# A change to a kernel

A Trainium2 kernel in raw Bass. Each change is traced through the code before it is run; then its result is given, and at the end why.

## The inputs

From the reference program:

~~~python
kernel_name = 'mk_adaln_ffn_d1_seqx_r8_489a11'
~~~

The reference program's inputs, by name, type and shape:

~~~text
x: float32 [8, 128, 256]
cond_2048: float32 [8, 256]
L0_cond_ada_w: float32 [256, 1536]
L0_cond_ada_b: float32 [1536]
L0_cond_qkv_w: float32 [256, 6144]
L0_cond_qkv_b: float32 [6144]
L0_cond_out_w: float32 [2048, 256]
L0_cond_out_b: float32 [256]
L0_cond_ffn_w1: float32 [256, 1024]
L0_cond_ffn_b1: float32 [1024]
L0_cond_ffn_w2: float32 [1024, 256]
L0_cond_ffn_b2: float32 [256]
L0_ffn_W_fc: float32 [1024, 256]
L0_ffn_W_proj: float32 [256, 1024]
~~~

## The kernel

This version passes the check below. Parts that the changes do not touch are left out, as marked.

~~~python
from contextlib import ExitStack
import concourse.bass as bass
from concourse import mybir
F32 = mybir.dt.float32
F32R = mybir.dt.float32r
BF16 = mybir.dt.bfloat16
ALU = mybir.AluOpType
ACT = mybir.ActivationFunctionType
AX = mybir.AxisListType
P = 128
B = 8
D = 256
KD = D // P
H = 16
HG = 4
NG = H // HG
SQ = 4
NQ = B // SQ
TQ = SQ * P
HID = 1024
NC = HID // P
UG = NQ * HG
NU = NG * UG
GROUP = 64
SCALE = float(P) ** -0.5
LN_EPS = 1e-6
RMS_EPS = 2.0 ** -23
CLIP = 172 * 2.0 ** -34
HALF_UP = 257.0 / 512.0
SHIFT1, SCALE1, GATE1, SHIFT2, SCALE2, GATE2 = (KD * n for n in range(6))
NA = 6 * KD
QB, KB, VB = NA, NA + H, NA + 2 * H
OB = NA + 3 * H
F1B = OB + KD
F2B = F1B + NC
NBIAS = F2B + KD
BQ, BK, BV, BS, BT, BO, BY = 0, 1, 2, 3, 4, 5, 6
def adaln_block(nc, x, cond, ada_w, ada_b, qkv_w, qkv_b, out_w, out_b, ffn_w1, ffn_b1, ffn_w2, ffn_b2,
                w_fc, w_proj, out):
    ctx = ExitStack()
    with ctx:
        def sb(name, shape, dt=F32):
            return ctx.enter_context(nc.sbuf_tensor(name, shape, dt))
        def sem(name):
            return ctx.enter_context(nc.semaphore(name))
        xt = sb("xt", [P, B, D])
# ... lines 47 to 63 left out
        w2_hi = sb("w2_hi", [P, NC * D], F32R)
        w2_lo = sb("w2_lo", [P, NC * D], F32R)
        v_hi = sb("v_hi", [P, B, HG * P], F32R)
        v_lo = sb("v_lo", [P, B, HG * P], F32R)
        q_hi = sb("q_hi", [P, TQ], F32R)
        q_lo = sb("q_lo", [P, TQ], F32R)
        k_hi = sb("k_hi", [P, TQ], F32R)
        k_lo = sb("k_lo", [P, TQ], F32R)
        prob = sb("prob", [P, 2, SQ, P])
        p_hi = sb("p_hi", [P, TQ], F32R)
        p_lo = sb("p_lo", [P, TQ], F32R)
        o_hi = sb("o_hi", [P, TQ], F32R)
        o_lo = sb("o_lo", [P, TQ], F32R)
        negmax = sb("negmax", [P, 2, SQ])
        nbias = sb("nbias", [P, 2, SQ])
        rowsum = sb("rowsum", [P, 2, SQ])
        rinv = sb("rinv", [P, 2, SQ])
        hbuf = sb("hbuf", [P, 2, TQ])
        PIECE = 2 * D
        NS = 2 * PIECE // GROUP
# ... lines 84 to 92 left out
        bias = sb("bias", [P, NBIAS])
        ada = sb("ada", [P, NA, B])
        ident = sb("ident", [P, P])
# ... lines 96 to 105 left out
        rows = t_up[:, :].bitcast(F32)
        crow, arow, brow = rows[0:B, 0:D], rows[0:NA, D:D + P], rows[0:NBIAS - NA, D + P:D + 2 * P]
        ada_w1 = hbuf[:, :, :]
        ada_w2 = xr[:, :, :].rearrange("p (k a) d -> p k (a d)", k=KD)
        raw_w1 = raw_qk[:, :, :].rearrange("p a b -> p (a b)")
        relu = raw_qk[:, :, :]
        w1T = wqk_hi[:, :, :].rearrange("p a b -> p (a b)")
        w2T = wqk_lo[:, :, :].rearrange("p a b -> p (a b)")
        junk = hbuf
        bank = [ctx.enter_context(nc.psum_tensor(f"bank{n}", [P, TQ], F32)) for n in range(8)]
        cond_in, arow_in, bias_in, ada1_in, ada2_in = (
            sem(n) for n in ("cond_in", "arow_in", "bias_in", "ada1_in", "ada2_in"))
        x_in = [sem(f"x{n}_in") for n in range(NQ)]
        wqk_in, wv_in, wo_in, tern_in = sem("wqk_in"), sem("wv_in"), sem("wo_in"), sem("tern_in")
        w1_in, w2_in, out_done_dma = sem("w1_in"), sem("w2_in"), sem("out_stored")
        zeroed, ident_set, half_set = sem("zeroed"), sem("ident_set"), sem("half_set")
        small_t, small_cp = sem("small_t"), sem("small_cp")
        ada_mm, ada_ready, ada_sum = sem("ada_mm"), sem("ada_ready"), sem("ada_sum")
        st_done, mv_done, ve_done, rstd_done, xn_done, xt_done = (
            sem(n) for n in ("st_done", "mv_done", "ve_done", "rstd_done", "xn_done", "xt_done"))
        mod_a, mod_d, xs_hi, xs_lo = sem("mod_a"), sem("mod_d"), sem("xs_hi"), sem("xs_lo")
        wqk_h, wqk_l, wv_h, wv_l, wo_h, wo_l = (
            sem(n) for n in ("wqk_h", "wqk_l", "wv_h", "wv_l", "wo_h", "wo_l"))
        w1_h, w1_l, w2_h, w2_l = (sem(n) for n in ("w1_h", "w1_l", "w2_h", "w2_l"))
        q_mm, k_mm, s_mm, t_mm, v_mm, pv_mm, out_mm = (
            sem(n) for n in ("q_mm", "k_mm", "s_mm", "t_mm", "v_mm", "pv_mm", "out_mm"))
        q_h, k_h, exp_done, p_h, o_h, v_h = (sem(n) for n in ("q_h", "k_h", "exp_done", "p_h", "o_h", "v_h"))
        max_done, nb_done, rinv_done, q_l, k_l, p_l, o_l, v_l, y_acc = (
            sem(n) for n in ("max_done", "nb_done", "rinv_done", "q_l", "k_l", "p_l", "o_l", "v_l", "y_acc"))
        norm_done = sem("norm_done")
        t_cast, t_summed, t_scaled, t_thrd, t_cmp, t_q, t_done = (
            sem(n) for n in ("t_cast", "t_summed", "t_scaled", "t_thrd", "t_cmp", "t_q", "t_done"))
        gated, gt_mm, xr_done, xrt_mm, xrT_done = (
            sem(n) for n in ("gated", "gt_mm", "xr_done", "xrt_mm", "xrT_done"))
        f1_mm, gelu_done, h_h, h_l, f2_mm, f2_gated, x3_done = (
            sem(n) for n in ("f1_mm", "gelu_done", "h_h", "h_l", "f2_mm", "f2_gated", "x3_done"))
        wt_mm, wt_cp = sem("wt_mm"), sem("wt_cp")
        z_mm, relu_done, sq_done, ssq_done, ht_mm, ht_h, ht_l, y3_mm, fin = (
            sem(n) for n in ("z_mm", "relu_done", "sq_done", "ssq_done", "ht_mm", "ht_h", "ht_l", "y3_mm", "fin"))
        ms_done, me_done, rms_done = sem("ms_done"), sem("me_done"), sem("rms_done")
        block = ctx.enter_context(nc.Block())
        qkv_v = qkv_w.rearrange("(k p) (s g n) -> g s p k n", p=P, s=3, g=NG)
        out_v = out_w.rearrange("(g a p) d -> g p a d", g=NG, a=HG)
        w2_v = ffn_w2.rearrange("(n c p) d -> n p c d", n=2, p=P)
        fc_v = w_fc.rearrange("(g n p) d -> g p n d", g=NG, p=P)
        proj_v = w_proj.rearrange("(m p) (g c) -> g p m c", p=P, g=NG)
        V_AT = {1: (4, 5), 2: (6, 7), 5: (0, 1), 6: (2, 3)}
        W1_AT = {4: (0, 1), 5: (2,), 6: (3,)}
        W2_AT = {2: 0, 3: 1, 6: 2, 7: 3}
        V_FIRST = (BV, BT, BO, BV)
        def v_count(G, j, n):
            return UG * G + SQ + 2 * {1: 0, 2: 1, 5: 2, 6: 3}[j] + n + 1
        def group_units(G, js, last=False):
            for j in js:
                g, jj = (G, j) if j < UG else (G + 1, j - UG)
                vs = V_AT.get(jj, ())
                if last and jj in (5, 6):
                    vs = ()
                yield g, jj, vs, not (last and jj == UG - 1)
        def cols(quad, s=None):
            return slice(quad * TQ, (quad + 1) * TQ) if s is None else slice((quad * SQ + s) * P, (quad * SQ + s + 1) * P)
        @block.sync
        def _(sp):
            sp.dma_start(xt[:, 0:SQ, :], x[0:SQ].rearrange("b t d -> t b d")).then_inc(x_in[0], 16)
            sp.dma_start(crow, cond).then_inc(cond_in, 16)
            sp.dma_start(arow, ada_b.rearrange("(n p) -> n p", p=P)).then_inc(arow_in, 16)
            sp.dma_start(ada_w1, ada_w[:, 0:2 * D].rearrange("(k p) n -> p k n", p=P)).then_inc(ada1_in, 16)
            sp.dma_start(xt[:, SQ:B, :], x[SQ:B].rearrange("b t d -> t b d")).then_inc(x_in[1], 16)
            for s in range(2):
                sp.dma_start(raw_qk[:, s * KD:(s + 1) * KD, :], qkv_v[0, s]).then_inc(wqk_in, 16)
            sp.dma_start(raw_v[:, :, :], qkv_v[0, 2]).then_inc(wv_in, 16)
            for src, at, n in ((qkv_b, QB, 3 * H), (out_b, OB, KD), (ffn_b1, F1B, NC), (ffn_b2, F2B, KD)):
                sp.dma_start(brow[at - NA:at - NA + n, :], src.rearrange("(n p) -> n p", p=P)).then_inc(bias_in, 16)
            sp.dma_start(ada_w2, ada_w[:, 2 * D:6 * D].rearrange("(k p) n -> p k n", p=P)).then_inc(ada2_in, 16)
            sp.dma_start(raw_o[:, :, :], out_v[0]).then_inc(wo_in, 16)
            sp.dma_start(raw_w2[:, :].rearrange("p (c d) -> p c d", c=NC // 2), w2_v[0]).then_inc(w2_in, 16)
            sp.dma_start(t_raw[:, 0, :].rearrange("p (n d) -> p n d", n=2), fc_v[0]).then_inc(tern_in, 16)
            sp.dma_start(t_raw[:, 1, :].rearrange("p (m c) -> p m c", m=2), proj_v[0]).then_inc(tern_in, 16)
            with sp.Fori(0, NG - 1) as G:
                sp.wait_ge(wv_l, KD * G + KD)
                sp.nop(nofuse=True)
                sp.dma_start(raw_v[:, :, :], qkv_v[bass.ds(G + 1, 1), 2].rearrange("a p k n -> p (a k) n")).then_inc(wv_in, 16)
                sp.wait_ge(wqk_l, HG * G + HG)
                sp.nop(nofuse=True)
                for s in range(2):
                    sp.dma_start(raw_qk[:, s * KD:(s + 1) * KD, :],
                                 qkv_v[bass.ds(G + 1, 1), s].rearrange("a p k n -> p (a k) n")).then_inc(wqk_in, 16)
                sp.wait_ge(wo_l, 2 * G + 2)
                sp.nop(nofuse=True)
                sp.dma_start(raw_o[:, :, :], out_v[bass.ds(G + 1, 1)].rearrange("g p a d -> p (g a) d")).then_inc(wo_in, 16)
                sp.wait_ge(t_cast, G + 1)
                sp.nop(nofuse=True)
                sp.dma_start(t_raw[:, 0, :].rearrange("p (n d) -> p n d", n=2),
                             fc_v[bass.ds(G + 1, 1)].rearrange("g p n d -> p (g n) d")).then_inc(tern_in, 16)
                sp.dma_start(t_raw[:, 1, :].rearrange("p (m c) -> p m c", m=2),
                             proj_v[bass.ds(G + 1, 1)].rearrange("g p m c -> p (g m) c")).then_inc(tern_in, 16)
            sp.wait_ge(wqk_l, HG * NG)
            sp.dma_start(raw_w1.rearrange("p (k n) -> p k n", k=KD), ffn_w1.rearrange("(k p) n -> p k n", p=P)).then_inc(w1_in, 16)
            sp.wait_ge(w2_l, 2)
            sp.dma_start(raw_w2[:, :].rearrange("p (c d) -> p c d", c=NC // 2), w2_v[1]).then_inc(w2_in, 16)
            for b in range(B):
                sp.wait_ge(fin, b + 1)
                sp.dma_start(out[b], xr[:, b, :]).then_inc(out_done_dma, 16)
            sp.wait_ge(out_done_dma, 16 * B)
        @block.gpsimd
        def _(pool):
            nc.gpsimd.memset(ident[:, :], 0.0).then_inc(zeroed, 1)
            nc.gpsimd.memset(neg_half[:, :], -0.5).then_inc(half_set, 1)
            pool.wait_ge(zeroed, 1)
            nc.gpsimd.affine_select(out=ident[:, :], in_=ident[:, :], compare_op=ALU.not_equal, fill=1.0,
                                    base=0, pattern=[[-1, P]], channel_multiplier=1).then_inc(ident_set, 1)
            def lo_part(lo, raw, hi, hi_sem, count, lo_sem):
                pool.wait_ge(hi_sem, count)
                nc.gpsimd.tensor_tensor(lo, raw, hi.bitcast(F32), ALU.subtract).then_inc(lo_sem, 1)
            def wv_lo_part(k, count):
                lo_part(wv_lo[:, k, :], raw_v[:, k, :], wv_hi[:, k, :], wv_h, count, wv_l)
            def wqk_lo_part(a, count):
                s = slice(a * P, (a + 1) * P)
                lo_part(wqk_lo[:, :, s], raw_qk[:, :, s], wqk_hi[:, :, s], wqk_h, count, wqk_l)
            def wo_lo_part(n, count):
                s = slice(2 * n, 2 * n + 2)
                lo_part(wo_lo[:, s, :], raw_o[:, s, :], wo_hi[:, s, :], wo_h, count, wo_l)
            def w1_lo_part(n):
                s = slice(n * TQ, (n + 1) * TQ)
                lo_part(w1_lo[:, s], raw_w1[:, s], w1_hi[:, s], w1_h, n + 1, w1_l)
            def w2_lo_part(n):
                s, r = slice(n * TQ, (n + 1) * TQ), slice(n % 2 * TQ, (n % 2 + 1) * TQ)
                lo_part(w2_lo[:, s], raw_w2[:, r], w2_hi[:, s], w2_h, n + 1, w2_l)
# ... lines 234 to 246 left out
            def ternary_signs(G):
                pool.wait_ge(t_cmp, 2 * G + 2)
                nc.gpsimd.tensor_tensor(t_up[:, :], t_up[:, :], t_dn[:, :], ALU.subtract).then_inc(t_q, 1)
# ... lines 250 to 255 left out
            def unit(G, j, last=False):
                normalise(UG * G + j, j)
                if j == 0:
                    wqk_lo_part(3, HG * G + 4)
                if j == 1:
                    wo_lo_part(0, 2 * G + 1)
                if j == 2:
                    wo_lo_part(1, 2 * G + 2)
                if last:
                    if j in W2_AT:
                        w2_lo_part(W2_AT[j])
                    if j in (4, 5, 6):
                        for n in W1_AT[j]:
                            w1_lo_part(n)
                    return
                if j in (3, 4):
                    wv_lo_part(j - 3, KD * G + KD + j - 2)
                if j == 5:
                    wqk_lo_part(0, HG * G + HG + 1)
                    wqk_lo_part(1, HG * G + HG + 2)
                if j == 6:
                    wqk_lo_part(2, HG * G + HG + 3)
# ... lines 278 to 299 left out
            for b in range(B):
# ... lines 301 to 304 left out
                pool.wait_ge(ssq_done, 2 * b + 2)
                nc.gpsimd.tensor_tensor(ms[:, b:b + 1], ssq[:, b, 0:1], ssq[:, b, 1:2], ALU.add).then_inc(ms_done, 1)
                pool.wait_ge(ms_done, b + 1)
                nc.gpsimd.tensor_scalar(ms[:, b:b + 1], ms[:, b:b + 1], 1.0 / HID, RMS_EPS, ALU.mult, ALU.add).then_inc(me_done, 1)
                pool.wait_ge(me_done, b + 1)
                nc.gpsimd.tensor_tensor(rms[:, b:b + 1], ms[:, b:b + 1], neg_half[:, 0:1], ALU.pow).then_inc(rms_done, 1)
        @block.scalar
        def _(act):
            def hi_part(hi, raw, hi_sem):
                nc.scalar.activation(hi, raw, ACT.Copy).then_inc(hi_sem, 1)
            def wv_hi_part(k, loaded):
                act.wait_ge(wv_in, loaded)
                hi_part(wv_hi[:, k, :], raw_v[:, k, :], wv_h)
            def wqk_hi_part(a, loaded):
                act.wait_ge(wqk_in, loaded)
                hi_part(wqk_hi[:, :, a * P:(a + 1) * P], raw_qk[:, :, a * P:(a + 1) * P], wqk_h)
            def wo_hi_part(n, loaded):
                act.wait_ge(wo_in, loaded)
                hi_part(wo_hi[:, 2 * n:2 * n + 2, :], raw_o[:, 2 * n:2 * n + 2, :], wo_h)
            def modulate(e, shift, scale, src):
                quad = e % NQ
                act.wait_ge(xt_done, e + 1)
                act.wait_ge(ada_ready, 1 if e < NQ else 2)
                if e >= 1:
                    act.wait_ge(xs_lo, KD * e)
                for s in range(SQ):
                    b = quad * SQ + s
                    m = nc.scalar.activation(xfull[:, 0, s * P:(s + 1) * P], src[0][:, s * P:(s + 1) * P], ACT.Identity,
                                             bias=ada[:, shift, b:b + 1], scale=ada[:, scale, b:b + 1])
                m.then_inc(mod_a, 1)
                act.wait_ge(mod_a, e + 1)
                hi_part(x_hi[:, 0, cols(quad)], xfull[:, 0, :], xs_hi)
                act.wait_ge(mod_d, e + 1)
                hi_part(x_hi[:, 1, cols(quad)], xfull[:, 1, :], xs_hi)
            def biased_hi(hi, psum, at, ready, count, hi_sem):
                act.wait_ge(ready, count)
                act.nop(nofuse=True)
                nc.scalar.activation(hi[:, :], psum[:, :], ACT.Identity, bias=bias[:, bass.ds(at, 1)]).then_inc(hi_sem, 1)
            def v_hi_part(b, count, src=BV):
                act.wait_ge(v_mm, count)
                hi_part(v_hi[:, b, :], bank[src][:, :], v_h)
            def p_hi_part(i):
                act.wait_ge(t_mm, i + 1)
                hi_part(p_hi[:, :], bank[BT][:, :], p_h)
            def o_hi_part(G, j):
                biased_hi(o_hi, bank[BO], HG * G + VB + j % HG, pv_mm, UG * G + j + 1, o_h)
            def before(G, j):
                return (G, j - 1) if j else (G - 1, UG - 1)
            def unit(G, j, vs, more, last=False):
                i = UG * G + j
                if not (isinstance(i, int) and i == 0):
                    p_hi_part(i - 1)
                act.wait_ge(nb_done, i + 1)
                for s in range(SQ):
                    e = nc.scalar.activation(prob[:, j % 2, s, :], bank[BS][:, s * P:(s + 1) * P], ACT.Exp,
                                             bias=nbias[:, j % 2, s:s + 1], scale=SCALE,
                                             accum_out=rowsum[:, j % 2, s:s + 1])
                e.then_inc(exp_done, 1)
                if j == 0:
                    wqk_hi_part(3, 32 * G + 32)
                if j == 1:
                    wo_hi_part(0, 16 * G + 16)
                if j == 2:
                    wo_hi_part(1, 16 * G + 16)
                if not last:
                    if j == 2:
                        act.wait_ge(tern_in, 32 * G + 32)
                        nc.scalar.activation(t_bf[:, :], t_raw[:, :, :].rearrange("p a b -> p (a b)"), ACT.Copy).then_inc(t_cast, 1)
                    if j in (3, 4):
                        wv_hi_part(j - 3, 16 * G + 32)
                    if j == 5:
                        wqk_hi_part(0, 32 * G + 64)
                        wqk_hi_part(1, 32 * G + 64)
                    if j == 6:
                        wqk_hi_part(2, 32 * G + 64)
                else:
                    if j == 2:
                        act.wait_ge(tern_in, 32 * NG)
                        nc.scalar.activation(t_bf[:, :], t_raw[:, :, :].rearrange("p a b -> p (a b)"), ACT.Copy).then_inc(t_cast, 1)
                    if j in W2_AT:
                        n = W2_AT[j]
                        act.wait_ge(w2_in, 16 * (n // 2 + 1))
                        hi_part(w2_hi[:, n * TQ:(n + 1) * TQ], raw_w2[:, n % 2 * TQ:(n % 2 + 1) * TQ], w2_h)
                    for n in W1_AT.get(j, ()):
                        act.wait_ge(w1_in, 16)
                        s = slice(n * TQ, (n + 1) * TQ)
                        hi_part(w1_hi[:, s], raw_w1[:, s], w1_h)
                if more:
                    G1, j1 = (G, j + 1) if j < UG - 1 else (G + 1, 0)
                    biased_hi(q_hi, bank[BQ], HG * G1 + QB + j1 % HG, q_mm, i + 2, q_h)
                    biased_hi(k_hi, bank[BK], HG * G1 + KB + j1 % HG, k_mm, i + 2, k_h)
                if vs:
                    v_hi_part(vs[0], v_count(G, j, 0))
                if not (isinstance(i, int) and i == 0):
                    o_hi_part(*before(G, j))
                if vs:
                    v_hi_part(vs[1], v_count(G, j, 1))
            wqk_hi_part(0, 32)
            for k in range(KD):
                wv_hi_part(k, 16)
            modulate(0, SHIFT1, SCALE1, bank[0:2])
            wqk_hi_part(1, 32)
            modulate(1, SHIFT1, SCALE1, bank[6:8])
            act.wait_ge(small_cp, 3)
            biased_hi(q_hi, bank[BQ], QB, q_mm, 1, q_h)
            biased_hi(k_hi, bank[BK], KB, k_mm, 1, k_h)
            v_hi_part(0, 1)
            wqk_hi_part(2, 32)
            unit(0, 0, (), True)
            for b in range(1, SQ):
                v_hi_part(b, b + 1, V_FIRST[b])
            unit(0, 1, V_AT[1], True)
            with act.Fori(0, NG - 1) as G:
                for g, j, vs, more in group_units(G, range(2, UG + 2)):
                    unit(g, j, vs, more)
# ... lines 420 to 422 left out
            def copy_xrT(quad):
                act.wait_ge(xrt_mm, quad + 1)
                for c in range(KD):
                    m = nc.scalar.activation(yT[:, c, cols(quad)], bank[2 + c][:, :], ACT.Copy)
                m.then_inc(xrT_done, 1)
            copy_xrT(0)
            modulate(2, SHIFT2, SCALE2, bank[0:2])
            o_hi_part(NG - 1, UG - 1)
            def ffn1_gelu(quad, c):
                n = NC * quad + c
                act.wait_ge(f1_mm, n + 1)
                if n >= 2:
                    act.wait_ge(h_l, n - 1)
                nc.scalar.activation(hbuf[:, n % 2, :], bank[BT + n % 2][:, :], ACT.Gelu,
                                     bias=bias[:, F1B + c:F1B + c + 1]).then_inc(gelu_done, 1)
                act.wait_ge(gelu_done, n + 1)
                hi_part(v_hi[:, c, :], hbuf[:, n % 2, :], h_h)
            def x3_hi(quad):
                for k in range(KD):
                    act.wait_ge(x3_done, KD * quad + k + 1)
                    hi_part(x_hi[:, k, cols(quad)], xfull[:, k, :], xs_hi)
            for c in range(NC):
                ffn1_gelu(0, c)
# ... lines 446 to 463 left out
            def sum_squares(b):
                for n in range(2):
                    act.wait_ge(sq_done, 2 * b + n + 1)
                    if 2 * b + n >= 1:
                        act.wait_ge(ssq_done, 2 * b + n)
                    nc.scalar.activation(junk[:, n, :], relu[:, 2 * (b % 2) + n, :], ACT.Square,
                                         accum_out=ssq[:, b, n:n + 1]).then_inc(ssq_done, 1)
            relu_of(0)
            x3_hi(1)
            for b in range(B):
                if b + 1 < B:
                    relu_of(b + 1)
                sum_squares(b)
                act.wait_ge(ht_mm, b + 1)
                for n in range(2):
                    hi_part(v_hi[:, 2 * (b % 2) + n, :], bank[BT + n][:, :], ht_h)
        @block.vector
        def _(dve):
            nc.vector.memset(yT[:, :, :], 0.0).then_inc(y_acc, 1)
            dve.wait_ge(ident_set, 1)
            nc.vector.tensor_copy(ident_bf[:, :], ident[:, :]).then_inc(ident_set, 1)
            def stats_of(e, src):
                quad = e % NQ
                for s in range(SQ):
                    m = nc.vector.bn_stats(stats[:, e * SQ + s, :], src[:, quad * SQ + s, :])
# ... lines 489 to 506 left out
            def modulate(e, shift, scale, src):
                quad = e % NQ
                dve.wait_ge(xt_done, e + 1)
                dve.wait_ge(ada_ready, 1 if e < NQ else 2)
                if e:
                    dve.wait_ge(xs_lo, KD * e)
                for s in range(SQ):
                    b = quad * SQ + s
                    m = nc.vector.tensor_scalar(xfull[:, 1, s * P:(s + 1) * P], src[1][:, s * P:(s + 1) * P],
                                                ada[:, scale + 1, b:b + 1], ada[:, shift + 1, b:b + 1], ALU.mult, ALU.add)
                m.then_inc(mod_d, 1)
                dve.wait_ge(mod_d, e + 1)
                split_lo(quad, KD * e)
            def split_lo(quad, count):
                for k in range(KD):
                    dve.wait_ge(xs_hi, count + k + 1)
                    nc.vector.tensor_tensor(x_lo[:, k, cols(quad)], xfull[:, k, :], x_hi[:, k, cols(quad)].bitcast(F32),
                                            ALU.subtract).then_inc(xs_lo, 1)
            def biased_lo(lo, psum, at, hi, ready, count, lo_sem):
                dve.wait_ge(ready, count)
                nc.vector.scalar_tensor_tensor(out=lo[:, :], in0=psum[:, :], scalar=bias[:, bass.ds(at, 1)],
                                               in1=hi[:, :].bitcast(F32), op0=ALU.add, op1=ALU.subtract).then_inc(lo_sem, 1)
            def plain_lo(lo, psum, hi, ready, count, lo_sem):
                dve.wait_ge(ready, count)
                nc.vector.tensor_tensor(lo, psum, hi.bitcast(F32), ALU.subtract).then_inc(lo_sem, 1)
            def v_lo_part(b, count, src=BV):
                plain_lo(v_lo[:, b, :], bank[src][:, :], v_hi[:, b, :], v_h, count, v_l)
            def p_lo_part(i):
                plain_lo(p_lo[:, :], bank[BT][:, :], p_hi[:, :], p_h, i + 1, p_l)
            def o_lo_part(G, j):
                biased_lo(o_lo, bank[BO], HG * G + VB + j % HG, o_hi, o_h, UG * G + j + 1, o_l)
            def before(G, j):
                return (G, j - 1) if j else (G - 1, UG - 1)
            def accumulate(i, G, quad, last=False):
                dve.wait_ge(out_mm, i + 1)
                dve.wait_ge(y_acc, NQ * G + quad + 1)
                for c in range(KD):
                    y = yT[:, c, cols(quad)]
                    if last:
                        m = nc.vector.scalar_tensor_tensor(out=y, in0=bank[BY + c][:, :], scalar=bias[:, OB + c:OB + c + 1], in1=y,
                                                           op0=ALU.add, op1=ALU.add)
                    else:
                        m = nc.vector.tensor_tensor(y, bank[BY + c][:, :], y, ALU.add)
                m.then_inc(y_acc, 1)
                if last:
                    dve.wait_ge(y_acc, NQ * G + quad + 2)
                    for c in range(KD):
                        y = yT[:, c, cols(quad)].rearrange("p (s t) -> p s t", s=SQ)
                        m = nc.vector.tensor_tensor(y, y, seq_scale(GATE1 + c, quad), ALU.mult)
                    m.then_inc(gated, 1)
            def seq_scale(chunk, quad):
                return ada[:, chunk, quad * SQ:(quad + 1) * SQ].unsqueeze(2).broadcast_to([P, SQ, P])
            def ternary_scale(G):
                dve.wait_ge(t_cast, G + 1)
                w = t_bf[:, :].rearrange("p (s c) -> p s c", c=GROUP)
                nc.vector.tensor_reduce(t_sum[:, :], w, axis=AX.X, op=ALU.add, apply_absolute_value=True).then_inc(t_summed, 1)
                dve.wait_ge(t_summed, G + 1)
                nc.vector.tensor_scalar(t_scale[:, :], t_sum[:, :], 1.0 / GROUP, CLIP, ALU.mult, ALU.max).then_inc(t_scaled, 1)
                dve.wait_ge(t_scaled, G + 1)
                nc.vector.tensor_scalar(t_thr[:, :], t_scale[:, :], HALF_UP, None, ALU.mult).then_inc(t_thrd, 1)
            def ternary_compare(G, sign):
                dve.wait_ge(t_thrd, G + 1)
# ... lines 569 to 572 left out
            def add_residual(quad):
# ... lines 574 to 579 left out
                dve.wait_ge(xr_done, quad + 1)
            def unit(G, j, vs, more, last=False):
                i = UG * G + j
                first = isinstance(i, int) and i == 0
                dve.wait_ge(s_mm, i + 1)
                nc.vector.tensor_reduce(negmax[:, j % 2, :], bank[BS][:, :].rearrange("p (s t) -> p s t", s=SQ),
                                        axis=AX.X, op=ALU.max, negate=True).then_inc(max_done, 1)
                dve.wait_ge(max_done, i + 1)
                nc.vector.tensor_scalar(nbias[:, j % 2, :], negmax[:, j % 2, :], SCALE, None, ALU.mult).then_inc(nb_done, 1)
                if not first:
                    p_lo_part(i - 1)
                if last and j == UG - 1:
                    add_residual(0)
                dve.wait_ge(exp_done, i + 1)
                nc.vector.reciprocal(rinv[:, j % 2, :], rowsum[:, j % 2, :]).then_inc(rinv_done, 1)
                if j == 4:
                    ternary_scale(G)
                if j in (5, 6):
                    ternary_compare(G, 1 if j == 5 else -1)
                if more:
                    G1, j1 = (G, j + 1) if j < UG - 1 else (G + 1, 0)
                    biased_lo(q_lo, bank[BQ], HG * G1 + QB + j1 % HG, q_hi, q_h, i + 2, q_l)
                    biased_lo(k_lo, bank[BK], HG * G1 + KB + j1 % HG, k_hi, k_h, i + 2, k_l)
                if vs:
                    v_lo_part(vs[0], v_count(G, j, 0))
                if j == 5:
                    accumulate(i - 2, G, 0, last)
                if j == 1 and not (isinstance(G, int) and G == 0):
                    accumulate(i - 2, G - 1, 1)
                if last and j == UG - 1:
                    stats_of(2, xr)
                if not first:
                    o_lo_part(*before(G, j))
                if vs:
                    v_lo_part(vs[1], v_count(G, j, 1))
# ... lines 615 to 655 left out
            def h_lo_part(quad, c):
                n = NC * quad + c
                plain_lo(v_lo[:, c, :], hbuf[:, n % 2, :], v_hi[:, c, :], h_h, n + 1, h_l)
            def x3_steps(quad):
                def gate(c):
                    def step():
                        if c == 0:
                            dve.wait_ge(f2_mm, quad + 1)
                            dve.wait_ge(xs_lo, KD * (4 + quad))
                        nc.vector.scalar_tensor_tensor(
                            out=xfull[:, c, :].rearrange("p (s t) -> p s t", s=SQ), in0=bank[BY + c][:, :].rearrange("p (s t) -> p s t", s=SQ),
                            scalar=bias[:, F2B + c:F2B + c + 1], in1=seq_scale(GATE2 + c, quad),
                            op0=ALU.add, op1=ALU.mult).then_inc(f2_gated, 1)
                    return step
                def residual(c):
                    def step():
                        dve.wait_ge(f2_gated, KD * quad + c + 1)
                        dve.wait_ge(xrT_done, quad + 1)
                        nc.vector.tensor_tensor(xfull[:, c, :], xfull[:, c, :], yT[:, c, cols(quad)], ALU.add).then_inc(x3_done, 1)
                    return step
                return gate(0), gate(1), residual(0), residual(1)
# ... lines 677 to 699 left out
            split_lo(1, KD * 5)
            def finish(b):
                dve.wait_ge(y3_mm, b + 1)
                dve.wait_ge(rms_done, b + 1)
                nc.vector.scalar_tensor_tensor(out=xr[:, b, :], in0=bank[BY + b % 2][:, 0:D], scalar=rms[:, b:b + 1],
                                               in1=xt[:, b, :], op0=ALU.mult, op1=ALU.add).then_inc(fin, 1)
            for b in range(B):
                for n in range(2):
                    p = 2 * (b % 2) + n
                    plain_lo(v_lo[:, p, :], bank[BT + n][:, :], v_hi[:, p, :], ht_h, 2 * b + n + 1, ht_l)
                if b:
                    finish(b - 1)
            finish(B - 1)
        @block.tensor
        def _(pe):
            def split_mm(dst, terms, start=True, stop=True):
                for n, (ah, al, bh, bl) in enumerate(terms):
                    nc.tensor.matmul(dst, ah, bh, start=start and n == 0, stop=False)
                    nc.tensor.matmul(dst, ah, bl, start=False, stop=False)
                    m = nc.tensor.matmul(dst, al, bh, start=False, stop=stop and n == len(terms) - 1)
                return m
            def project(dst, qk, a, quad):
                return split_mm(dst[:, :], [(wqk_hi[:, qk * KD + k, a * P:(a + 1) * P], wqk_lo[:, qk * KD + k, a * P:(a + 1) * P],
                                             x_hi[:, k, cols(quad)], x_lo[:, k, cols(quad)]) for k in range(KD)])
            def qk_products(G, j):
                a, quad = j % HG, j // HG
                pe.wait_ge(wqk_l, HG * G + a + 1)
                project(bank[BQ], 0, a, quad).then_inc(q_mm, 1)
                project(bank[BK], 1, a, quad).then_inc(k_mm, 1)
            def v_block(G, b, count, dst=BV, earlier=1):
                pe.wait_ge(wv_l, KD * G + KD)
                if not (isinstance(count, int) and count <= earlier):
                    pe.wait_ge(v_l, count - earlier)
                split_mm(bank[dst][:, :], [(x_hi[:, k, b * P:(b + 1) * P], x_lo[:, k, b * P:(b + 1) * P],
                                           wv_hi[:, k, :], wv_lo[:, k, :]) for k in range(KD)]).then_inc(v_mm, 1)
            def scores(i, first):
                pe.wait_ge(k_l, i + 1)
                if not first:
                    pe.wait_ge(exp_done, i)
                for s in range(SQ):
                    t = slice(s * P, (s + 1) * P)
                    m = split_mm(bank[BS][:, t], [(q_hi[:, t], q_lo[:, t], k_hi[:, t], k_lo[:, t])])
                m.then_inc(s_mm, 1)
            def transpose_p(i, j):
                pe.wait_ge(norm_done, i + 1)
                for s in range(SQ):
                    m = nc.tensor.transpose(bank[BT][:, s * P:(s + 1) * P], prob[:, j % 2, s, :], ident[:, :])
                m.then_inc(t_mm, 1)
            def pv(G, j):
                a, quad = j % HG, j // HG
                pe.wait_ge(p_l, UG * G + j + 1)
                pe.wait_ge(v_l, UG * G + SQ * (quad + 1))
                for s in range(SQ):
                    b, h, t = quad * SQ + s, slice(a * P, (a + 1) * P), slice(s * P, (s + 1) * P)
                    m = split_mm(bank[BO][:, t], [(v_hi[:, b, h], v_lo[:, b, h], p_hi[:, t], p_lo[:, t])])
                m.then_inc(pv_mm, 1)
            def out_product(G, j):
                a, quad = j % HG, j // HG
                pe.wait_ge(o_l, UG * G + j + 1)
                pe.wait_ge(wo_l, 2 * G + 1 + a // 2)
                if a == 0:
                    pe.wait_ge(y_acc, NQ * G + quad + 1)
                for c in range(KD):
                    m = split_mm(bank[BY + c][:, :], [(wo_hi[:, a, c * P:(c + 1) * P], wo_lo[:, a, c * P:(c + 1) * P],
                                                       o_hi[:, :], o_lo[:, :])], start=a == 0, stop=a == HG - 1)
                m.then_inc(out_mm, 1)
            def before(G, j, n):
                return (G, j - n) if j >= n else (G - 1, UG + j - n)
            def unit(G, j, vs, more, extra=None):
                i = UG * G + j
                known = isinstance(i, int)
                scores(i, known and i == 0)
                if not known or i >= 1:
                    transpose_p(i - 1, (j - 1) % 2)
                if more:
                    qk_products(*((G, j + 1) if j < UG - 1 else (G + 1, 0)))
                if extra:
                    extra()
                VG = G + 1 if j in (5, 6) else G
                if vs:
                    v_block(VG, vs[0], v_count(G, j, 0))
                if not known or i >= 2:
                    out_product(*before(G, j, 2))
                if not known or i >= 1:
                    pv(*before(G, j, 1))
                if vs:
                    v_block(VG, vs[1], v_count(G, j, 1))
            pe.wait_ge(ident_set, 1)
            pe.wait_ge(cond_in, 16)
            for k in range(KD):
                m = nc.tensor.transpose(bank[7][:, k * B:(k + 1) * B], crow[:, k * P:(k + 1) * P], ident[0:B, 0:B])
            m.then_inc(small_t, 1)
            pe.wait_ge(arow_in, 16)
            nc.tensor.transpose(bank[6][:, 0:NA], arow, ident[0:NA, 0:NA]).then_inc(small_t, 1)
            def ada_product(c0, c1, w):
                for c in range(c0, c1):
# ... lines 796 to 799 left out
            def transpose_x(e, dst):
                pe.wait_ge(xn_done, e + 1)
                for k in range(KD):
                    for s in range(SQ):
                        m = nc.tensor.transpose(dst[k][:, s * P:(s + 1) * P], xn[:, s, k * P:(k + 1) * P], ident[:, :])
                m.then_inc(xt_done, 1)
# ... lines 806 to 811 left out
            pe.wait_ge(bias_in, 64)
            nc.tensor.transpose(bank[4][:, 0:NBIAS - NA], brow, ident[0:NBIAS - NA, 0:NBIAS - NA]).then_inc(small_t, 1)
            pe.wait_ge(xs_lo, KD)
            qk_products(0, 0)
            v_block(0, 0, 1)
            pe.wait_ge(ada2_in, 16)
            pe.wait_ge(ada_ready, 1)
            ada_product(GATE1, NA, ada_w2)
            scores(0, True)
            qk_products(0, 1)
            pe.wait_ge(small_cp, 3)
            pe.wait_ge(ada_ready, 2)
            for b in range(1, SQ):
                v_block(0, b, b + 1, V_FIRST[b], 3)
            pe.wait_ge(xs_lo, 2 * KD)
            pe.wait_ge(v_l, 3)
            unit(0, 1, V_AT[1], True)
            with pe.Fori(0, NG - 1) as G:
                for g, j, vs, more in group_units(G, range(2, UG + 2)):
                    unit(g, j, vs, more)
            def transpose_y(quad):
                pe.wait_ge(gated, quad + 1)
                for s in range(SQ):
                    for c in range(KD):
                        m = nc.tensor.transpose(bank[s // 2][:, (s % 2) * D + c * P:(s % 2) * D + (c + 1) * P],
                                                yT[:, c, cols(quad, s)], ident[:, :])
                m.then_inc(gt_mm, 1)
            def transpose_xr(quad):
                pe.wait_ge(xr_done, quad + 1)
                for c in range(KD):
                    for s in range(SQ):
                        m = nc.tensor.transpose(bank[2 + c][:, s * P:(s + 1) * P], xr[:, quad * SQ + s, c * P:(c + 1) * P], ident[:, :])
                m.then_inc(xrt_mm, 1)
            for g, j, vs, more in group_units(NG - 1, range(2, UG), last=True):
                unit(g, j, vs, more, extra=(lambda: transpose_y(0)) if j == UG - 1 else None)
            transpose_p(NU - 1, 1)
            transpose_xr(0)
            out_product(NG - 1, UG - 2)
            pv(NG - 1, UG - 1)
            transpose_x(2, bank[0:2])
            out_product(NG - 1, UG - 1)
            def ffn1(quad, c):
                n = NC * quad + c
                if n >= 2:
                    pe.wait_ge(gelu_done, n - 1)
                split_mm(bank[BT + n % 2][:, :],
                         [(w1_hi[:, k * HID + c * P:k * HID + (c + 1) * P], w1_lo[:, k * HID + c * P:k * HID + (c + 1) * P],
                           x_hi[:, k, cols(quad)], x_lo[:, k, cols(quad)]) for k in range(KD)]).then_inc(f1_mm, 1)
            def ffn2(quad, c):
                for n in range(NC):
                    if c == 0:
                        pe.wait_ge(h_l, NC * quad + n + 1)
                    w = slice(n * D + c * P, n * D + (c + 1) * P)
                    m = split_mm(bank[BY + c][:, :], [(w2_hi[:, w], w2_lo[:, w], v_hi[:, n, :], v_lo[:, n, :])],
                                 start=n == 0, stop=n == NC - 1)
                if c == KD - 1:
                    m.then_inc(f2_mm, 1)
            pe.wait_ge(xs_lo, 3 * KD)
            pe.wait_ge(w1_l, 4)
            pe.wait_ge(o_l, NU)
            for c in range(NC):
                ffn1(0, c)
                if c == 2:
                    transpose_y(1)
            pe.wait_ge(w2_l, 4)
            pe.wait_ge(y_acc, NQ * NG + 1)
            transpose_x(3, bank[0:2])
            pe.wait_ge(xrT_done, 1)
            transpose_xr(1)
            for c in range(KD):
                ffn2(0, c)
            pe.wait_ge(xs_lo, 4 * KD)
            for c in range(NC):
                ffn1(1, c)
            pe.wait_ge(t_done, NG)
            pe.wait_ge(ident_set, 2)
            pe.wait_ge(xrT_done, 2)
# ... lines 889 to 906 left out
            def ternary1(b):
                quad = b // SQ
                if b % SQ == 0:
                    pe.wait_ge(xs_lo, KD * (5 + quad))
                if b >= 2:
                    pe.wait_ge(relu_done, 2 * b - 2)
# ... lines 913 to 916 left out
                        for part in (x_hi, x_lo):
                            m = nc.tensor.matmul(dst[:, :], part[:, k, b * P:(b + 1) * P], w,
                                                 start=k == 0 and part is x_hi, stop=k == KD - 1 and part is x_lo)
                    m.then_inc(z_mm, 1)
            def transpose_h(b):
                pe.wait_ge(sq_done, 2 * b + 2)
                if b:
                    pe.wait_ge(ht_l, 2 * b)
                for c in range(NC):
                    m = nc.tensor.transpose(bank[BT + c // 4][:, (c % 4) * P:(c % 4 + 1) * P],
                                            relu[:, 2 * (b % 2) + c // 4, (c % 4) * P:(c % 4 + 1) * P], ident[:, :])
                m.then_inc(ht_mm, 1)
            def ternary2(b):
                pe.wait_ge(ht_l, 2 * b + 2)
                if b >= 2:
                    pe.wait_ge(fin, b - 1)
                for c in range(NC):
                    for part in (v_hi, v_lo):
                        m = nc.tensor.matmul(bank[BY + b % 2][:, 0:D],
                                             part[:, 2 * (b % 2) + c // 4, (c % 4) * P:(c % 4 + 1) * P], w2T[:, c * D:(c + 1) * D],
                                             start=c == 0 and part is v_hi, stop=c == NC - 1 and part is v_lo)
                m.then_inc(y3_mm, 1)
# ... lines 939 to 947 left out
_INS = ['x', 'cond_2048', 'L0_cond_ada_w', 'L0_cond_ada_b', 'L0_cond_qkv_w', 'L0_cond_qkv_b', 'L0_cond_out_w',
        'L0_cond_out_b', 'L0_cond_ffn_w1', 'L0_cond_ffn_b1', 'L0_cond_ffn_w2', 'L0_cond_ffn_b2',
        'L0_ffn_W_fc', 'L0_ffn_W_proj']
_OUTS = [((8, 128, 256), 'float32')]
def kernel(**inputs):
# ... lines 953 to 958 left out
    for name in _INS:
        a = _np.ascontiguousarray(inputs[name])
        arrays[f"in_{name}_dram"] = a
        args.append(nc.dram_tensor(f"in_{name}_dram", a.shape, _mybir.dt.from_np(a.dtype), kind="ExternalInput").ap())
    for i, (shape, dtype) in enumerate(_OUTS):
        dt = _mybir.dt.from_np(_np.dtype(dtype))
        args.append(nc.dram_tensor(f"out_{i}_dram", shape, dt, kind="ExternalOutput").ap())
# ... lines 966 to 969 left out
~~~

## The check

Each version is built for the chip and then run in the instruction-level simulator with its race detector on. The run must end, and the outputs must be finite and agree with the reference within bounds. A version can fail by a data race, a semaphore race, a deadlock, NaN or inf, wrong values, a read of memory that it has not written, or a refusal by the build. The simulator fills memory that was never written with NaN and refuses most reads of bytes that still belong to an earlier tile.

## Change 1, to the kernel above

~~~diff
--- before.py
+++ after.py
@@ -34,7 +34,7 @@
 F1B = OB + KD
 F2B = F1B + NC
 NBIAS = F2B + KD
-BQ, BK, BV, BS, BT, BO, BY = 0, 1, 2, 3, 4, 5, 6
+BQ, BK, BV, BS, BO, BY = 0, 1, 2, 3, 4, 6
 def adaln_block(nc, x, cond, ada_w, ada_b, qkv_w, qkv_b, out_w, out_b, ffn_w1, ffn_b1, ffn_w2, ffn_b2,
                 w_fc, w_proj, out):
     ctx = ExitStack()
@@ -70,8 +70,7 @@
         k_hi = sb("k_hi", [P, TQ], F32R)
         k_lo = sb("k_lo", [P, TQ], F32R)
         prob = sb("prob", [P, 2, SQ, P])
-        p_hi = sb("p_hi", [P, TQ], F32R)
-        p_lo = sb("p_lo", [P, TQ], F32R)
+        p_split = sb("p_split", [P, SQ, 2, P], F32R)
         o_hi = sb("o_hi", [P, TQ], F32R)
         o_lo = sb("o_lo", [P, TQ], F32R)
         negmax = sb("negmax", [P, 2, SQ])
@@ -112,7 +111,12 @@
         w1T = wqk_hi[:, :, :].rearrange("p a b -> p (a b)")
         w2T = wqk_lo[:, :, :].rearrange("p a b -> p (a b)")
         junk = hbuf
-        bank = [ctx.enter_context(nc.psum_tensor(f"bank{n}", [P, TQ], F32)) for n in range(8)]
+        pv_left = hbuf[:, 0, :]
+        bank = [ctx.enter_context(nc.psum_tensor(f"bank{n}", [P, TQ], F32)) for n in range(BO)]
+        pv_pair = ctx.enter_context(nc.psum_tensor("pv_pair", [P, 2 * TQ], F32))
+        bank += [pv_pair[:, 0:TQ], pv_pair[:, TQ:2 * TQ]]
+        bank += [ctx.enter_context(nc.psum_tensor(f"bank{n}", [P, TQ], F32)) for n in range(BY, 8)]
+        pv_main, pv_rest = (pv_pair[:, :].rearrange("p (s x t) -> p s x t", s=SQ, x=2)[:, :, n, :] for n in range(2))
         cond_in, arow_in, bias_in, ada1_in, ada2_in = (
             sem(n) for n in ("cond_in", "arow_in", "bias_in", "ada1_in", "ada2_in"))
         x_in = [sem(f"x{n}_in") for n in range(NQ)]
@@ -130,6 +134,7 @@
         q_mm, k_mm, s_mm, t_mm, v_mm, pv_mm, out_mm = (
             sem(n) for n in ("q_mm", "k_mm", "s_mm", "t_mm", "v_mm", "pv_mm", "out_mm"))
         q_h, k_h, exp_done, p_h, o_h, v_h = (sem(n) for n in ("q_h", "k_h", "exp_done", "p_h", "o_h", "v_h"))
+        o_main = sem("o_main")
         max_done, nb_done, rinv_done, q_l, k_l, p_l, o_l, v_l, y_acc = (
             sem(n) for n in ("max_done", "nb_done", "rinv_done", "q_l", "k_l", "p_l", "o_l", "v_l", "y_acc"))
         norm_done = sem("norm_done")
@@ -152,7 +157,7 @@
         V_AT = {1: (4, 5), 2: (6, 7), 5: (0, 1), 6: (2, 3)}
         W1_AT = {4: (0, 1), 5: (2,), 6: (3,)}
         W2_AT = {2: 0, 3: 1, 6: 2, 7: 3}
-        V_FIRST = (BV, BT, BO, BV)
+        V_FIRST = (BV, BO, BO + 1, BY)
         def v_count(G, j, n):
             return UG * G + SQ + 2 * {1: 0, 2: 1, 5: 2, 6: 3}[j] + n + 1
         def group_units(G, js, last=False):
@@ -339,15 +344,15 @@
             def biased_hi(hi, psum, at, ready, count, hi_sem):
                 act.wait_ge(ready, count)
                 act.nop(nofuse=True)
-                nc.scalar.activation(hi[:, :], psum[:, :], ACT.Identity, bias=bias[:, bass.ds(at, 1)]).then_inc(hi_sem, 1)
+                nc.scalar.activation(hi, psum, ACT.Identity, bias=bias[:, bass.ds(at, 1)]).then_inc(hi_sem, 1)
             def v_hi_part(b, count, src=BV):
                 act.wait_ge(v_mm, count)
                 hi_part(v_hi[:, b, :], bank[src][:, :], v_h)
             def p_hi_part(i):
                 act.wait_ge(t_mm, i + 1)
-                hi_part(p_hi[:, :], bank[BT][:, :], p_h)
+                hi_part(p_split[:, :, 0, :], bank[BV][:, :].rearrange("p (s t) -> p s t", s=SQ), p_h)
             def o_hi_part(G, j):
-                biased_hi(o_hi, bank[BO], HG * G + VB + j % HG, pv_mm, UG * G + j + 1, o_h)
+                biased_hi(o_hi[:, :].rearrange("p (s t) -> p s t", s=SQ), pv_main, HG * G + VB + j % HG, pv_mm, UG * G + j + 1, o_h)
             def before(G, j):
                 return (G, j - 1) if j else (G - 1, UG - 1)
             def unit(G, j, vs, more, last=False):
@@ -391,8 +396,8 @@
                         hi_part(w1_hi[:, s], raw_w1[:, s], w1_h)
                 if more:
                     G1, j1 = (G, j + 1) if j < UG - 1 else (G + 1, 0)
-                    biased_hi(q_hi, bank[BQ], HG * G1 + QB + j1 % HG, q_mm, i + 2, q_h)
-                    biased_hi(k_hi, bank[BK], HG * G1 + KB + j1 % HG, k_mm, i + 2, k_h)
+                    biased_hi(q_hi[:, :], bank[BQ][:, :], HG * G1 + QB + j1 % HG, q_mm, i + 2, q_h)
+                    biased_hi(k_hi[:, :], bank[BK][:, :], HG * G1 + KB + j1 % HG, k_mm, i + 2, k_h)
                 if vs:
                     v_hi_part(vs[0], v_count(G, j, 0))
                 if not (isinstance(i, int) and i == 0):
@@ -406,8 +411,8 @@
             wqk_hi_part(1, 32)
             modulate(1, SHIFT1, SCALE1, bank[6:8])
             act.wait_ge(small_cp, 3)
-            biased_hi(q_hi, bank[BQ], QB, q_mm, 1, q_h)
-            biased_hi(k_hi, bank[BK], KB, k_mm, 1, k_h)
+            biased_hi(q_hi[:, :], bank[BQ][:, :], QB, q_mm, 1, q_h)
+            biased_hi(k_hi[:, :], bank[BK][:, :], KB, k_mm, 1, k_h)
             v_hi_part(0, 1)
             wqk_hi_part(2, 32)
             unit(0, 0, (), True)
@@ -433,7 +438,7 @@
                 act.wait_ge(f1_mm, n + 1)
                 if n >= 2:
                     act.wait_ge(h_l, n - 1)
-                nc.scalar.activation(hbuf[:, n % 2, :], bank[BT + n % 2][:, :], ACT.Gelu,
+                nc.scalar.activation(hbuf[:, n % 2, :], bank[BO + n % 2][:, :], ACT.Gelu,
                                      bias=bias[:, F1B + c:F1B + c + 1]).then_inc(gelu_done, 1)
                 act.wait_ge(gelu_done, n + 1)
                 hi_part(v_hi[:, c, :], hbuf[:, n % 2, :], h_h)
@@ -476,7 +481,7 @@
                 sum_squares(b)
                 act.wait_ge(ht_mm, b + 1)
                 for n in range(2):
-                    hi_part(v_hi[:, 2 * (b % 2) + n, :], bank[BT + n][:, :], ht_h)
+                    hi_part(v_hi[:, 2 * (b % 2) + n, :], bank[BO + n][:, :], ht_h)
         @block.vector
         def _(dve):
             nc.vector.memset(yT[:, :, :], 0.0).then_inc(y_acc, 1)
@@ -532,9 +537,17 @@
             def v_lo_part(b, count, src=BV):
                 plain_lo(v_lo[:, b, :], bank[src][:, :], v_hi[:, b, :], v_h, count, v_l)
             def p_lo_part(i):
-                plain_lo(p_lo[:, :], bank[BT][:, :], p_hi[:, :], p_h, i + 1, p_l)
+                plain_lo(p_split[:, :, 1, :], bank[BV][:, :].rearrange("p (s t) -> p s t", s=SQ), p_split[:, :, 0, :], p_h, i + 1, p_l)
             def o_lo_part(G, j):
-                biased_lo(o_lo, bank[BO], HG * G + VB + j % HG, o_hi, o_h, UG * G + j + 1, o_l)
+                i = UG * G + j
+                dve.wait_ge(o_h, i + 1)
+                if not isinstance(i, int) or i:
+                    dve.wait_ge(o_l, i)
+                left, hi, lo = (t.rearrange("p (s t) -> p s t", s=SQ) for t in (pv_left, o_hi[:, :], o_lo[:, :]))
+                nc.vector.scalar_tensor_tensor(out=left, in0=pv_main, scalar=bias[:, bass.ds(HG * G + VB + j % HG, 1)],
+                                               in1=hi.bitcast(F32), op0=ALU.add, op1=ALU.subtract).then_inc(o_main, 1)
+                dve.wait_ge(o_main, i + 1)
+                nc.vector.tensor_tensor(lo, pv_rest, left, ALU.add).then_inc(o_l, 1)
             def before(G, j):
                 return (G, j - 1) if j else (G - 1, UG - 1)
             def accumulate(i, G, quad, last=False):
@@ -706,7 +719,7 @@
             for b in range(B):
                 for n in range(2):
                     p = 2 * (b % 2) + n
-                    plain_lo(v_lo[:, p, :], bank[BT + n][:, :], v_hi[:, p, :], ht_h, 2 * b + n + 1, ht_l)
+                    plain_lo(v_lo[:, p, :], bank[BO + n][:, :], v_hi[:, p, :], ht_h, 2 * b + n + 1, ht_l)
                 if b:
                     finish(b - 1)
             finish(B - 1)
@@ -740,18 +753,23 @@
                     t = slice(s * P, (s + 1) * P)
                     m = split_mm(bank[BS][:, t], [(q_hi[:, t], q_lo[:, t], k_hi[:, t], k_lo[:, t])])
                 m.then_inc(s_mm, 1)
-            def transpose_p(i, j):
+            def transpose_p(i, j, blocks=None):
                 pe.wait_ge(norm_done, i + 1)
+                if blocks is not None:
+                    pe.wait_ge(v_l, blocks)
                 for s in range(SQ):
-                    m = nc.tensor.transpose(bank[BT][:, s * P:(s + 1) * P], prob[:, j % 2, s, :], ident[:, :])
+                    m = nc.tensor.transpose(bank[BV][:, s * P:(s + 1) * P], prob[:, j % 2, s, :], ident[:, :])
                 m.then_inc(t_mm, 1)
             def pv(G, j):
                 a, quad = j % HG, j // HG
                 pe.wait_ge(p_l, UG * G + j + 1)
                 pe.wait_ge(v_l, UG * G + SQ * (quad + 1))
                 for s in range(SQ):
-                    b, h, t = quad * SQ + s, slice(a * P, (a + 1) * P), slice(s * P, (s + 1) * P)
-                    m = split_mm(bank[BO][:, t], [(v_hi[:, b, h], v_lo[:, b, h], p_hi[:, t], p_lo[:, t])])
+                    b, h = quad * SQ + s, slice(a * P, (a + 1) * P)
+                    at = 2 * s * P
+                    nc.tensor.matmul(pv_pair[:, at:at + 2 * P], v_hi[:, b, h], p_split[:, s, :, :].rearrange("p x t -> p (x t)"),
+                                     start=True, stop=False)
+                    m = nc.tensor.matmul(pv_pair[:, at:at + P], v_lo[:, b, h], p_split[:, s, 0, :], start=False, stop=True)
                 m.then_inc(pv_mm, 1)
             def out_product(G, j):
                 a, quad = j % HG, j // HG
@@ -768,15 +786,17 @@
             def unit(G, j, vs, more, extra=None):
                 i = UG * G + j
                 known = isinstance(i, int)
+                after_v = j in ((2, 3) if known and G == NG - 1 else (2, 3, 6, 7))
                 scores(i, known and i == 0)
                 if not known or i >= 1:
-                    transpose_p(i - 1, (j - 1) % 2)
+                    transpose_p(i - 1, (j - 1) % 2, UG * G + SQ + {2: 2, 3: 4, 6: 6, 7: 8}[j] if after_v else None)
                 if more:
                     qk_products(*((G, j + 1) if j < UG - 1 else (G + 1, 0)))
                 if extra:
                     extra()
                 VG = G + 1 if j in (5, 6) else G
                 if vs:
+                    pe.wait_ge(p_l, i)
                     v_block(VG, vs[0], v_count(G, j, 0))
                 if not known or i >= 2:
                     out_product(*before(G, j, 2))
@@ -822,9 +842,10 @@
             pe.wait_ge(small_cp, 3)
             pe.wait_ge(ada_ready, 2)
             for b in range(1, SQ):
-                v_block(0, b, b + 1, V_FIRST[b], 3)
-            pe.wait_ge(xs_lo, 2 * KD)
-            pe.wait_ge(v_l, 3)
+                if V_FIRST[b] == BY:
+                    pe.wait_ge(xs_lo, 2 * KD)
+                v_block(0, b, b + 1, V_FIRST[b], SQ)
+            pe.wait_ge(v_l, 1)
             unit(0, 1, V_AT[1], True)
             with pe.Fori(0, NG - 1) as G:
                 for g, j, vs, more in group_units(G, range(2, UG + 2)):
@@ -845,16 +866,16 @@
             for g, j, vs, more in group_units(NG - 1, range(2, UG), last=True):
                 unit(g, j, vs, more, extra=(lambda: transpose_y(0)) if j == UG - 1 else None)
             transpose_p(NU - 1, 1)
-            transpose_xr(0)
             out_product(NG - 1, UG - 2)
             pv(NG - 1, UG - 1)
+            transpose_xr(0)
             transpose_x(2, bank[0:2])
             out_product(NG - 1, UG - 1)
             def ffn1(quad, c):
                 n = NC * quad + c
                 if n >= 2:
                     pe.wait_ge(gelu_done, n - 1)
-                split_mm(bank[BT + n % 2][:, :],
+                split_mm(bank[BO + n % 2][:, :],
                          [(w1_hi[:, k * HID + c * P:k * HID + (c + 1) * P], w1_lo[:, k * HID + c * P:k * HID + (c + 1) * P],
                            x_hi[:, k, cols(quad)], x_lo[:, k, cols(quad)]) for k in range(KD)]).then_inc(f1_mm, 1)
             def ffn2(quad, c):
@@ -923,7 +944,7 @@
                 if b:
                     pe.wait_ge(ht_l, 2 * b)
                 for c in range(NC):
-                    m = nc.tensor.transpose(bank[BT + c // 4][:, (c % 4) * P:(c % 4 + 1) * P],
+                    m = nc.tensor.transpose(bank[BO + c // 4][:, (c % 4) * P:(c % 4 + 1) * P],
                                             relu[:, 2 * (b % 2) + c // 4, (c % 4) * P:(c % 4 + 1) * P], ident[:, :])
                 m.then_inc(ht_mm, 1)
             def ternary2(b):
~~~

### Trace

1. The diff in order.
 - Constants: `BT` goes, `BO` moves from bank 5 to bank 4, `BY` stays 6.
 - `p_hi`/`p_lo` become `p_split` [P, SQ, 2, P], F32R.
 - `pv_left` aliases `hbuf[:, 0, :]`. Banks 4 and 5 become one PSUM tensor `pv_pair`, with strided views `pv_main`/`pv_rest`.
 - New semaphore `o_main`. `V_FIRST` becomes banks 2, 4, 5, 6.
 - ACT: `biased_hi` takes access patterns; P is read from bank 2; `o_hi` is read from `pv_main`; gelu and h transposes are read at `BO + n`.
 - DVE: P low part from bank 2; `o_lo_part` in two instructions; `v_lo` at the end from `BO + n`.
 - PE: `transpose_p` into bank 2 with an optional `v_l` wait; `pv` as two matmuls; a `p_l` wait before `v_block`; changed prologue waits; `transpose_xr(0)` moved after the last `pv`; `ffn1` and `transpose_h` at `BO + n`.

2. Banks and space. The list is bank0..bank3, then the halves of `pv_pair`, then bank6 and bank7: eight entries, 8 banks of 2 KiB. The pair starts after four whole banks, so each half is one bank. `p_split` is 4*2*128*4 = 4096 bytes, equal to the two removed buffers. `BO + n` in gelu, `ffn1`, `transpose_h` and the final `v_hi`/`v_lo` is again 4 and 5, the banks that `BT + n` named. The printed code keeps no `BT`.

3. Shapes in `pv`. `at` is 0, 256, 512, 768, and 256 columns follow, so each output lies inside one bank. The moving operand `p_split[:, s, :, :]` is 256 contiguous columns, high then low. Does the second matmul add? `start=True` clears the bank's written-bits and sets those of its 256 columns; the `start=False` one on `at:at+P` finds bits set and adds. For s=1 the clear hits s=0's bits too, but s=0 is complete, and the Trainium skill's PSUM page says that only bits are cleared, not data. The result is main = v_hi*p_hi + v_lo*p_hi, rest = v_hi*p_lo: the same three products as before.

4. The rest columns never get `stop=True`. On the chip the same page says that `last_mm` behaves as 0x0 and that a synchronised read of a partial sum is allowed. The second matmul's `stop=True` lands in the same bank. Nothing shown supports a refusal; a small doubt stays about per-column bookkeeping.

5. Arithmetic of o. ACT writes `o_hi` = rounded(main + bias). DVE writes left = main + bias - `o_hi`, then `o_lo` = rest + left. The sum is main + rest + bias, as before. Each DVE instruction has one PSUM tensor input and one SBUF input. The 3-D `scalar_tensor_tensor` form also appears in `gate`. Reads of `pv_main` step 256 elements along one partition, across two adjacent banks, inside the tensor.

6. Ordering of `pv_left`. For i=0: wait `o_h`>=1, write left, `o_main`=1, wait, read, `o_l`=1. For i=1: `o_l`>=1 precedes the next write. For i=31: `o_l`>=31 and `o_main`>=32. Can it overwrite `ada_w1`, also in `hbuf`? The first write needs `o_h`>=1, hence `pv_mm`>=1. The `ada_w1` product itself is left out, but its result feeds `modulate(0)` through `ada_ready`, and `pv` comes later in PE's in-order stream. Can `ffn1_gelu(0,0)` overwrite it too early? It waits `f1_mm`, and PE issues `ffn1` after `pe.wait_ge(o_l, NU)`, raised by the last read of left.

7. `pv_pair` and `p_split` reuse. In unit i PE runs `out_product(i-2)`, with `o_l`>=i-1, before `pv(i-1)`; that count comes after DVE's read of the previous `pv_rest`. `p_split` for i is written after `t_mm`>=i+1, and that transpose follows `pv(i-1)` in PE order, where matmuls complete in program order. `p_lo` waits `p_h`. ACT and DVE therefore read one bank one after the other.

8. Bank 2 holds both v blocks and P. First trip, unit(0,1): `transpose_p(0)` follows `pe.wait_ge(v_l, 1)`, covering v block 0. Next `pe.wait_ge(p_l, 1)` holds v block 4 until both readers of P are done. Block 5 waits `v_l`>=5 (count 6, earlier 1).
 Unit(0,2): `transpose_p(1)` waits `v_l`>=0+4+2=6, which is block 5's count. Unit(0,3): 8. Units 6 and 7: 10 and 12, matching `v_count` at j=5 and 6, n=1. Where the unit before had no v blocks, its `pv` waited `p_l` for the P last in the bank.
 In the last group, j=5 and 6 have no v blocks, and `after_v` is cut to (2, 3), so no count above 32 is awaited. Blocks at j=1 of G=3 come from the loop's last trip with count 8*3+4+2=30, equal to the wait at j=2.

9. Do the new waits close a cycle? `p_l`>=i needs DVE's `p_lo_part(i-1)` in its unit i, after `s_mm` i+1 and the negmax steps, and ACT's `p_hi_part(i-1)`, the first item of its unit i. Both follow from `scores(i)` and `transpose_p(i-1)`, already issued. The `v_l` waits need only PE's unit before and the ACT and DVE tails of that unit; neither tail awaits the next transpose. No cycle.

10. Prologue. Blocks 1, 2 and 3 go to banks 4, 5 and 6; `count <= earlier` (4) skips waits, and no two blocks share a bank. Banks 4 and 5 were already used there under `small_cp`>=3 and `ada_ready`>=2. Bank 6 held x's transposes for `modulate(1)`: `xs_lo`>=4 is now awaited before block 3 and implies `mod_a`=2 and `mod_d`=2. That modulate depends on none of blocks 1 to 3. `pv(0,0)` writes banks 4 and 5 after `v_l`>=4; `out_product(0,0)` writes bank 6 in unit 2, after that. DVE's matching reads are left out; the helper's `src` argument is `V_FIRST` on ACT.

11. Tail. `transpose_p(31)` follows `pv(30)`, which waited `p_l`>=31. Then come `out_product(30)`, `pv(31)` with `p_l`>=32, and only afterwards `transpose_xr(0)` into banks 2 and 3. Bank 2's readers are done by `p_l`; bank 3's by `norm_done`>=32 as it follows the exponentials. Could the delayed `xrt_mm` block `p_l`=32? `copy_xrT(0)` stands on ACT after three unseen lines, and no printed line after it makes P's last high part; DVE's last `p_lo` is among left-out lines. `transpose_x(2)` already followed `pv(31)`, so that part of the order needs nothing new.

12. Other operands. `p_split[:, :, 0, :]` and `[:, :, 1, :]` are written as F32R by ACT and DVE before PE reads them. `o_main` has only DVE increments. The remaining `biased_lo` calls still receive banks 0 and 1, unchanged.

13. Weighing. No certain fault was found. The riskiest access is `transpose_p` overwriting v data in bank 2, closed by `pe.wait_ge(v_l, blocks)` and, the other way, `pe.wait_ge(p_l, i)`. The remaining doubts are the tail order in left-out lines and the open rest columns. A pass is expected.

Verdict before the run: it passes the check (chance of passing: 82 in 100).

### Result

The version passed the check.

## Why change 1 passed

A near version failed with a data race:

~~~text
PsumBankConflict: PSUM bank conflict (core 0): Activation READ(bank2) and the earlier PE WRITE(bank2) both use PSUM bank 2, partitions 0-31, and nothing orders them: the earlier instruction is PE instruction #1572 and engine Activation is only synchronized with PE instructions through #1568.
Prior Instruction I-3029 :  PE Matmult out=[dt.float32@bank2_set+384:[[512, 128], [1, 128]]] in=[dt.float32@ident_set:[[128, 128], [1, 128]], dt.float32@xr_set+768:[[2048, 128], [1, 128]]] start_tensor_calc=True stop_tensor_calc=True is_transpose=True tile_size=(128, 128) tile_position=(0, 0) 
[cut]
~~~

From that version to this one:

~~~diff
--- before.py
+++ after.py
@@ -867,7 +867,7 @@
                 unit(g, j, vs, more, extra=(lambda: transpose_y(0)) if j == UG - 1 else None)
             transpose_p(NU - 1, 1)
-            transpose_xr(0)
             out_product(NG - 1, UG - 2)
             pv(NG - 1, UG - 1)
+            transpose_xr(0)
             transpose_x(2, bank[0:2])
             out_product(NG - 1, UG - 1)
~~~

One place to break is the tail, because P's transpose now lands in bank 2 (`bank[BV]`), and `transpose_xr` also writes there through `bank[2 + c]`. Before the change P used bank 4, so `transpose_xr(0)` right after `transpose_p(NU - 1, 1)` met no reader of P.

In the near version that old order stood. The message gives the PE write as a transpose of `xr_set+768` into `bank2_set+384`, which is sequence 3 (3 * 256), c=0, fourth block (3 * 128). Activation is synchronised only through #1568, and the write is #1572. Four transposes into bank 2 separate them, which fits ACT having seen only `t_mm` from `transpose_p`. The Activation instruction is cut off. It is likely the last P high read, `act.wait_ge(t_mm, i + 1)`, because `copy_xrT` waits `xrt_mm`.

In the passing version `pv(NG - 1, UG - 1)` comes first, and its `pe.wait_ge(p_l, UG * G + j + 1)` asks for 24 + 7 + 1 = 32. DVE raises that after its own read of bank 2, which waits `p_h`, so both readers are done.

The deciding rule comes from the message, and the Trainium skill's PSUM page states it too: two engines on one bank and quadrant must be ordered.

On a chip. No chip run of this version is shown, and a pass in the simulator leaves that open.

The trace in hindsight. The forecast was right. Step 11 decided it: it placed `transpose_xr(0)` after `pv(31)` with `p_l`>=32 and closed bank 2 with "Bank 2's readers are done by `p_l`". Step 13 ranked v data against P in bank 2 as the riskiest access; those waits do hold (6, 8, 10, 12 recount), but the near version broke at the tail.

Step 11 rested on left-out lines for bank 3 (`normalise`), for the three ACT lines before `copy_xrT` and for DVE's last `p_lo`; step 10 for DVE's first v reads. The pass settles for the checker that the tail neither hangs nor races and that the rest columns without `stop=True` are accepted.

To carry over. When a PSUM buffer moves to another bank, list every other writer of that bank up to the end of the kernel, tail included, and check that each waits for the moved buffer's last readers on all engines.
